# A change to a kernel

A Trainium2 kernel in raw Bass. Each change is traced through the code before it is run; then its result is given, and at the end why.

## The kernel

This version passes the check below. Parts that the changes do not touch are left out, as marked.

~~~python
import itertools
from contextlib import ExitStack, contextmanager
import numpy as np
import concourse.bass as bass
from concourse import mybir
P = 128
F32 = mybir.dt.float32
I32 = mybir.dt.int32
ALU = mybir.AluOpType
ACT = mybir.ActivationFunctionType
AXX = mybir.AxisListType.X
BIG = 1e30
EPS = 1e-5
OFF_TABLE = 65536.0
STEPS = 6
class Stage:
    count = 0
    def __init__(self, nc):
        self.nc, self.sems, self.ctx = nc, [], ExitStack()
# ... lines 20 to 23 left out
    def sb(self, name, shape, dt=F32, n=None):
        if n is None:
            return self.ctx.enter_context(self.nc.sbuf_tensor(self.tag + name, shape, dt))
        return [self.ctx.enter_context(self.nc.sbuf_tensor(f"{self.tag}{name}{i}", shape, dt)) for i in range(n)]
    def ps(self, name, n):
        return [self.ctx.enter_context(self.nc.psum_tensor(f"{self.tag}{name}{i}", [P, 512], F32)) for i in range(n)]
    def sem(self, name, n=None):
        got = [self.nc.alloc_semaphore(self.tag + (name if n is None else f"{name}{i}")) for i in range(n or 1)]
        self.sems += got
        return got[0] if n is None else got
# ... lines 34 to 38 left out
def upto(sems, u, j, back=0, inc=1):
    n = len(sems)
    assert back <= n
    return sems[(u - back) % n], (j + 1 if u >= back else j + 0) * inc
class Chain:
    def __init__(self, eng, sem, per=None, turn=0):
        self.eng, self.sem, self.per = eng, sem, per
        self.base, self.k = (0 if per is None else turn * per), 0
# ... lines 47 to 49 left out
    def wait(self):
        self.eng.wait_ge(self.sem, self.base + self.k)
    def close(self):
        assert self.k == self.per, (self.k, self.per)
def heads(ap, h):
    return ap.rearrange("p (h j) -> p h j", h=h)
def col(ap, t):
    return ap[:, bass.ds(t, 1)]
def tile_of(tab, t):
    return tab[bass.ds(t, 1)].rearrange("o p d -> (o p) d")
class Net:
    def __init__(self, nc, a, ctx, edge_ctx):
        self.nc, self.a = nc, a
        self.N, self.D = a["x"].shape
        self.T = T = a["key_rows"].shape[0]
        self.R = R = T * P
        self.H, self.DE = 8, a["edge_attr_t"].shape[0]
        D, H = self.D, self.H
        self.C = C = D // P
        assert T % 4 == 0 and T <= P and C == 2 and self.N < OFF_TABLE
# ... lines 70 to 76 stand in the diff
        self.msg = dram("msg", [T, P, D])
        self.x3 = dram("x3", [T, P, D])
        self.h = dram("h", [2 * R, D])
        self.h2 = dram("h2", [2 * R, D])
        self.eq_tab = dram("eq_tab", [T, P, P])
        self.ends = dram("ends", [T, 2, D])
        self.rep = dram("rep", [self.N, 1], I32)
        sb = lambda name, shape, dt=F32: ctx.enter_context(nc.sbuf_tensor(name, shape, dt))
# ... lines 85 to 89 left out
        self.c12 = sb("c12", [P, D])
        self.col_names = ["b1", "bm1", "b_in"]
        self.cols = sb("cols", [P, 3, C])
        self.ident = sb("ident", [P, P])
        self.ones = sb("ones", [P, P])
        self.neg_half = sb("neg_half", [P, 8])
        self.index = sb("index", [P, T, 4], I32)
        self.upper = sb("upper", [T, T])
        self.table_row = sb("table_row", [P, T], I32)
# ... lines 99 to 104 stand in the diff
        self.w1x = sb("w1x", [P, C, D + 2 * H])
        self.w1s = sb("w1s", [P, C, D + H])
        self.w2 = sb("w2", [P, C, D])
        self.w_qv = sb("w_qv", [P, C, 2 * D])
        self.w_k = sb("w_k", [P, C, D])
# ... lines 110 to 114 left out
        self.att2 = sb("att2", [P, 2, D])
# ... lines 116 to 132 left out
        self.dots2 = sb("dots2", [P, 3, T])
        self.b1_dot = sb("b1_dot", [P, 1])
        self.scores = sb("scores", [P, 3 * H, T])
        self.passed = nc.alloc_semaphore("waits_passed")
def hold(net, eng, sem, value):
    eng.wait_ge(sem, value)
    eng.sem_inc(net.passed, 1)
class Segments:
    def __init__(self, net, st):
        T, H = net.T, net.H
        self.net, self.T = net, T
# ... lines 144 to 146 left out
        self.ends = st.sb("seg_ends", [T, 2, H])
        self.cross = st.sb("seg_cross", [T, 2, H])
        self.ask = st.sem("seg_ask")
        self.got = st.sem("seg_got")
        self.bank = st.ps("seg_bank", 4)
        self.asked = 0
        self.given = 0
    def cross_pe(self, pe, n, is_max):
        T, net, nc, bank = self.T, self.net, self.net.nc, self.bank
# ... lines 156 to 173 left out
        T, net, nc, m = self.T, self.net, self.net.nc, n * P
        V = nc.vector
# ... lines 176 to 196 left out
        T, net, nc, m = self.T, self.net, self.net.nc, n * P
        V = nc.vector
# ... lines 199 to 227 left out
def setup(net):
    nc, a, T, D, H, C, N, R = net.nc, net.a, net.T, net.D, net.H, net.C, net.N, net.R
    with Stage(nc) as st:
        key_in_i = st.sb("key_in_i", [P, T], I32)
        key_int = st.sb("key_int", [T, P + 1], I32)
# ... lines 233 to 247 left out
        loaded = st.sem("loaded")
# ... lines 249 to 258 left out
        chain = st.sem("dve_chain")
# ... lines 260 to 266 left out
        bank = st.ps("setup_bank", 4)
        block = st.ctx.enter_context(nc.Block())
# ... lines 269 to 282 left out
        def _(sp):
            with nc.allow_non_contiguous_dma("three biases as columns, once"):
                for dst, src in loads:
                    sp.dma_start(dst, src).then_inc(loaded, 16)
# ... lines 287 to 335 left out
        def _(act):
            act.wait_ge(transposed, 1)
            for m in range(C):
                mv = nc.scalar.activation(w1t[:, m, :], bank[m][:, 0:D], ACT.Copy)
            mv.then_inc(w1t_ready, 1)
            act.wait_ge(transposed, 2)
            for c in range(C):
                mv = nc.scalar.activation(net.w12[:, c, :], bank[2 + c][:, 0:D], ACT.Copy)
            mv.then_inc(w12_ready, 1)
        @block.vector
        def _(dve):
# ... lines 347 to 380 left out
            for k in range(2):
# ... lines 382 to 387 left out
                V.tensor_copy(net.att2[:, k, :], bank[1][:, 0:D]).then_inc(v_used, 1)
            dve.wait_ge(v_used, 2)
            ch.wait()
            ch(V.tensor_tensor(prod[:], net.att2[:, 0, :], net.att2[:, 1, :], ALU.add))
            ch.wait()
            ch(V.tensor_tensor(prod[:], prod[:], net.bc["b1"][:], ALU.mult))
            ch.wait()
# ... lines 395 to 400 stand in the diff
            ch(V.tensor_copy(pos_row[:], pos_row_i[:]))
            ch.wait()
            ch(V.tensor_scalar(diag[:, 0, :], net.ident[0:T, 0:T], key[:, 1:2], None, ALU.mult))
            ch(V.tensor_scalar(diag[:, 1, :], net.ident[0:T, 0:T], key[:, P - 1:P], None, ALU.mult))
            ch.wait()
            dve.sem_inc(diag_ready, 1)
            same = heads(net.same[:], H)
            ch(V.tensor_tensor(same[:, :, 2:P], key[:, 2:P].unsqueeze(1).broadcast_to([T, H, P - 2]),
                               key[:, 1:P - 1].unsqueeze(1).broadcast_to([T, H, P - 2]), ALU.is_equal))
# ... lines 410 to 454 left out
def ln_stats(net, dve, chain, j, S, ready, parts, var, slots=None):
    V = net.nc.vector
    slots = range(len(chain)) if slots is None else slots
# ... lines 458 to 474 left out
def dev_shift(net, gp, s, n, dev, shift, value):
    inv_dev(net, s, n).then_inc(dev, 1)
    hold(net, gp, dev, value)
    net.nc.gpsimd.tensor_tensor(s[:, 12:12 + n], s[:, 8:8 + n], s[:, 20:20 + n], ALU.mult).then_inc(shift, 1)
def normed_act(net, out, x, s, i):
    return net.nc.scalar.activation(out, x, ACT.Identity, bias=s[:, 12 + i:13 + i], scale=s[:, 20 + i:21 + i])
# ... lines 481 to 491 left out
def rows2(net, tab, t, i):
    return tab[bass.ds(t * P + i * net.R, P), :]
def keys_of(net, t):
    return net.a["key_out"][bass.ds(t, 1), :].broadcast_to([P, P])
def gather(net, out, table, index):
    return net.nc.gpsimd.indirect_dma_start(out, None, table, bass.IndirectOffsetOnAxis(index, 0))
class Unmet:
    G, POWERS, POWERED = 2, 4, 8
    def __init__(self, net, ctx, tag, units):
        nc = net.nc
        self.net, self.nc, self.D, self.C, self.N, self.tag, self.ctx = net, nc, net.D, net.C, net.N, tag, ctx
        self.rows = self.G * P
        self.units = units
        G, C, D = self.G, net.C, net.D
        self.U = self.sb("u", [P, G, D], 2)
# ... lines 507 to 510 left out
        self.S = self.sb("small", [P, 48], 2)
        self.projected, self.u_ready, self.var1_ready, self.scales_in, self.scaled = (
            self.sem(n) for n in ("projected", "u_ready", "var1_ready", "scales_in", "scaled"))
# ... lines 514 to 518 left out
    def sb(self, name, shape, n=None):
        if n is None:
            return self.ctx.enter_context(self.nc.sbuf_tensor(f"{self.tag}_{name}", shape, F32))
        return [self.ctx.enter_context(self.nc.sbuf_tensor(f"{self.tag}_{name}{i}", shape, F32)) for i in range(n)]
    def sem(self, name):
        return self.nc.alloc_semaphore(f"{self.tag}_{name}")
# ... lines 525 to 528 left out
    def past(eng, sem, value):
        if not isinstance(value, int) or value > 0:
            eng.wait_ge(sem, value)
    def transpose(self, pe, j, u):
        pe.wait_ge(self.x3_ready, j * 2 + (u + 1))
        self.past(pe, self.x3t_ready, j * 2 + u)
        for c in range(self.C):
            for g in range(self.G):
                mm = self.nc.tensor.transpose(self.tp[:, (2 * c + g) * P:(2 * c + g + 1) * P], self.X3[u][:, g, c * P:(c + 1) * P], self.net.ident[:])
        mm.then_inc(self.x3t_made, 1)
# ... lines 539 to 554 left out
        V, s = self.nc.vector, self.S[u]
# ... lines 556 to 559 left out
        V = self.nc.vector
        ch = Chain(dve, self.z_chain, 6, j * 2 + u)
# ... lines 562 to 570 left out
        V, s = self.nc.vector, self.S[u]
# ... lines 572 to 599 left out
        G, C, D = self.G, net.C, net.D
        self.XT = self.sb("xt", [P, C, G * P], 2)
# ... lines 602 to 604 left out
        self.stored = [self.sem(f"stored{u}") for u in range(2)]
# ... lines 606 to 609 left out
        self.pr, self.tp, self.hd, self.op = pr, tp, hd, op
# ... lines 611 to 614 left out
    def load(self, sp, j, u):
        self.past(sp, self.projected, j * 2 + (u - 1))
        row = self.first_row(j, u)
        sp.dma_start(self.XT[u][:], self.net.a["x_t"][:, bass.ds(row, self.rows)].rearrange("(c p) n -> p c n", p=P)).then_inc(self.xt_in[u], 16)
    def store(self, sp, j, u):
        sp.wait_ge(self.o_ready, j * 2 + (u + 1))
        if isinstance(j, int) and 2 * j + u == self.units - 1:
            sp.wait_ge(self.stored[1 - u], (j + 1) * 16)
        row = self.first_row(j, u)
        sp.dma_start(self.net.a["out"][bass.ds(row, self.rows), :].rearrange("(g p) d -> p g d", p=P), self.W[u][:]).then_inc(self.stored[u], 16)
# ... lines 625 to 669 left out
        V = self.nc.vector
# ... lines 671 to 749 left out
class Sources(Unmet):
    POWERS, POWERED = 6, 44
    def __init__(self, net, ctx):
        super().__init__(net, ctx, "s", net.T // 2)
        G, D = self.G, net.D
# ... lines 755 to 759 left out
        self.x1_out, self.x2_out, self.h_out = ([self.sem(f"{n}_stored{u}") for u in range(2)] for n in ("x1", "x2", "h"))
# ... lines 761 to 763 left out
        self.tp, self.hh = tp, hh
# ... lines 765 to 775 left out
        net, D = self.net, self.D
# ... lines 777 to 801 left out
        V, s = self.nc.vector, self.S[u]
# ... lines 803 to 806 left out
def project1(net):
    nc, a, D, C, T, H, R = net.nc, net.a, net.D, net.C, net.T, net.H, net.R
    NX, NH, AHEAD = 6, 4, 4
    with Stage(nc) as st:
        src = Sources(net, st.ctx)
        X = st.sb("a_x", [P, 2, D], n=NX)
        XT = st.sb("a_xt", [P, 4, P], n=2)
# ... lines 814 to 816 left out
        EQ = st.sb("a_equal", [P, P], n=NH)
        KI = st.sb("a_key_in", [P, T])
        got, k_in, hs_out, hd_out, eq_out = (st.sem(f"a_{n}", m) for n, m in (
            ("gathered", NX), ("keys_loaded", NH), ("hs_stored", NH), ("hd_stored", NH), ("equal_stored", NH)))
        tp_made, xt_ready, projected_d, projected_s, projected, hs_ready, hd_ready, eq_made, ki_ready = (st.sem(f"a_{n}") for n in (
            "transposed", "xt_ready", "projected_d", "projected_s", "projected", "hs_ready", "hd_ready", "equal_made", "key_in_ready"))
        hds, hss = (st.ps(f"a_ps_{n}", 2) for n in ("d", "s"))
        tps, prs = st.ps("a_ps", 2)
        src.banks(*st.ps("a_ps_rows", 2))
        TURNS = src.units + 5
        past = src.past
        block = st.ctx.enter_context(nc.Block())
# ... lines 829 to 863 left out
            def get(t):
                if t < T:
                    past(gp, tp_made, t - NX + 1)
                    for i in range(2):
                        gather(net, X[t % NX][:, i, :], a["x"], net.index[:, t, i:i + 1]).then_inc(got[t % NX], 16)
# ... lines 869 to 958 left out
            def equal(t):
                if t < T:
                    dve.wait_ge(k_in[t % NH], 16 * (t // NH + 1))
                    past(dve, eq_out[t % NH], 16 * (t // NH))
                    V.tensor_scalar(EQ[t % NH][:], KO[t % NH][:], KI[:, t:t + 1], None, ALU.is_equal).then_inc(eq_made, 1)
# ... lines 964 to 985 left out
def softmax(net, layer):
    nc, T, H = net.nc, net.T, net.H
# ... lines 988 to 990 left out
    with Stage(nc) as st:
        L = st.sb("sm_logits", [T, H * P])
        S = st.sb("sm_own", [T, H * P])
# ... lines 994 to 996 left out
        bank = st.ps("sm_bank", 4)
        rows_ready, rows_moved, exp_ask, exp_done, w_ready, cols_ready, chain = (st.sem(f"sm_{x}") for x in (
            "rows_ready", "rows_moved", "exp_ask", "exp_done", "weights_ready", "cols_ready", "dve_chain"))
        reps_out = st.sem("sm_reps_stored")
        srcs = [(L, h) for h in range(n)] + ([(S, h) for h in range(n)] if own else [])
        block = st.ctx.enter_context(nc.Block())
# ... lines 1003 to 1046 left out
        def _(dve):
# ... lines 1048 to 1083 left out
                ch(V.tensor_scalar(W[:, 0:m], W[:, 0:m], 1e-16, None, ALU.add))
            else:
                ch(V.tensor_scalar(W[:, 0:m], W[:, 0:m], 1e-16, None, ALU.max))
            ch.wait()
            ch(V.reciprocal(W[:, 0:m], W[:, 0:m]))
            ch.wait()
# ... lines 1090 to 1095 stand in the diff
            @block.gpsimd
            def _(gp):
                for t in range(T):
                    nc.gpsimd.indirect_dma_start(net.rep, bass.IndirectOffsetOnAxis(net.index[:, t, 2:3], 0), net.index[:, t, 3:4], None,
                                                 bounds_check=net.N - 1, oob_is_err=False).then_inc(reps_out, 16)
                gp.wait_ge(reps_out, 16 * T)
class Tiles:
    def __init__(self, net, st, n):
        self.net, self.n, self.w = net, n, net.D // 2
        self.keys = st.sb("keys_out", [P, P], I32, n=n)
        self.eq = st.sb("equal", [P, P], n=n)
        self.msg = st.sb("messages", [P, net.D], n=n)
        assert n * self.w <= 512
        self.pair = st.ctx.enter_context(net.nc.psum_tensor(st.tag + "sum_banks", [P, 2, 512], F32))
        self.summed = [st.sem(f"summed_{s}_", n) for s in range(2)]
        self.msg_ready = [st.sem(f"msg_ready_{s}_", n) for s in range(2)]
        self.first_carry = st.sem("first_carry")
    def half(self, s, u, rows=P):
        return self.pair[0:rows, s, u * self.w:(u + 1) * self.w]
    def total(self, u):
        return self.pair[:, :, u * self.w:(u + 1) * self.w]
    def halves(self, ap):
        return ap.rearrange("p (s w) -> p s w", s=2)
    def start(self, dve):
        for s in range(2):
            self.net.nc.vector.memset(self.half(s, self.n - 1, 1), 0.0).then_inc(self.first_carry, 1)
        dve.wait_ge(self.first_carry, 2)
    def equal(self, dve, u, j):
        net = self.net
        dve.wait_ge(*upto(self.summed[1], u, j, back=self.n))
        return net.nc.vector.tensor_scalar(self.eq[u][:], self.keys[u][:], col(net.key_in, j * self.n + u), None, ALU.is_equal)
    def carry(self, dve, u, j):
        for s in range(2):
            dve.wait_ge(*upto(self.summed[s], u, j, back=1))
            self.net.nc.vector.tensor_copy(self.msg[u][0:1, s * self.w:(s + 1) * self.w],
                                           self.half(s, (u - 1) % self.n, 1)).then_inc(self.msg_ready[s][u], 1)
    def sum_pe(self, pe, u, j):
        for s in range(2):
            pe.wait_ge(*upto(self.msg_ready[s], u, j))
            self.net.nc.tensor.matmul(self.half(s, u), self.eq[u][:], self.msg[u][:, s * self.w:(s + 1) * self.w],
                                      start=True, stop=True).then_inc(self.summed[s][u], 1)
def following(n, j, u):
    return (j, u + 1) if u + 1 < n else (j + 1, 0)
def turns_ahead(eng, turns, first, turn):
    first(0)
    with eng.Fori(0, turns - 1) as j:
        turn(j, True)
    turn(turns - 1, False)
def weighted(net, out, x, k, n, t):
    return net.nc.vector.tensor_tensor(heads(out, n), heads(x, n),
                                       net.scores[:, k:k + n, bass.ds(t, 1)].broadcast_to([P, n, net.D // n]), ALU.mult)
def gat1(net):
    nc, a, D, T, H = net.nc, net.a, net.D, net.T, net.H
    U, TURNS = 4, T // 4
    with Stage(nc) as st:
        ti = Tiles(net, st, n=U)
        X = st.sb("b_x", [P, 2, D], n=U)
        A = st.sb("b_own", [P, D], n=U)
        O = st.sb("b_out", [P, D], n=U)
        J = st.sb("b_junk", [P, 2, D], n=U)
        d2 = st.sb("b_dots", [P, 2], n=U)
        x_in, k_in, wx, aux, o_dst, dots, done, stored = (st.sem(f"b_{n}", U) for n in (
            "x_loaded", "keys_loaded", "weighted", "own_weighted", "out_ready", "dots_ready", "tile_done", "stored"))
        is_dst = st.sb("b_is_dst", [P, T])
        behind = st.sb("b_behind", [P, T])
        reps_in, rows = st.sem("b_reps_loaded"), st.sem("b_rows_chain")
        block = st.ctx.enter_context(nc.Block())
        @block.gpsimd
        def _(gp):
            for t in range(T):
                gather(net, net.rep_i[:, t:t + 1], net.rep, net.index[:, t, 0:1]).then_inc(reps_in, 16)
        @block.sync
        def _(sp):
            def load(j, u):
                sp.wait_ge(*upto(aux, u, j, back=U))
                sp.dma_start(X[u][:, 0, :], rows2(net, net.out1, j * U + u, 1)).then_inc(x_in[u], 16)
                sp.dma_start(X[u][:, 1, :], tile_of(net.proj_dst, j * U + u)).then_inc(x_in[u], 16)
                sp.dma_start(ti.keys[u][:], keys_of(net, j * U + u)).then_inc(k_in[u], 16)
# ... lines 1174 to 1185 left out
        def _(pe):
            with pe.Fori(0, TURNS) as j:
                for u in range(U):
                    ti.sum_pe(pe, u, j)
        @block.vector
        def _(dve):
            V = nc.vector
            ti.start(dve)
            def messages(j):
# ... lines 1195 to 1204 left out
            def turn(j, more):
                dve.wait_ge(*upto(ti.summed[1], U - 1, j))
                for u in range(U):
                    dve.wait_ge(*upto(aux, u, j))
                    dve.wait_ge(*upto(stored, u, j, back=U, inc=16))
                    V.tensor_tensor(ti.halves(O[u][:]), ti.total(u), ti.halves(A[u][:]), ALU.add).then_inc(o_dst[u], 1)
                if more:
                    messages(j + 1)
                for u in range(U):
# ... lines 1214 to 1218 left out
                    dve.wait_ge(*upto(dots, u, j, inc=2))
                    V.tensor_copy(net.dots2[:, 1:3, bass.ds(t, 1)], d2[u][:].unsqueeze(2)).then_inc(done[u], 1)
# ... lines 1221 to 1224 left out
            ch(V.tensor_scalar(behind[:], net.pos[:], float(net.R), None, ALU.add))
# ... lines 1226 to 1229 left out
            ch.wait()
            ch(V.tensor_tensor(net.src_rep[:], net.src_rep[:], is_dst[:], ALU.mult))
            ch.wait()
            ch(V.tensor_tensor(net.src_rep[:], net.src_rep[:], behind[:], ALU.add))
            ch.wait()
# ... lines 1235 to 1386 stand in the diff
    with Stage(nc) as st:
        X = st.sb("e_x", [P, 2, D], n=U)
        I = st.sb("e_i", [P, 2], I32, n=U)
        XT = st.sb("e_xt", [P, 4, P], n=2)
        KV = st.sb("e_k", [P, D], n=2)
        QK = st.sb("e_qk", [P, D], n=2)
        QV = st.sb("e_qv", [P, 2, D], n=2)
        bias = st.sb("e_bias", [P, 3, D])
        bias_in = st.sem("e_bias_loaded")
        biased = st.sem("e_biased", U)
        idx, got, tp, xt, pr, kv, qk, sc, stored = (st.sem(f"e_{n}", U) for n in (
            "index_ready", "gathered", "transposed", "xt_ready", "projected", "kv_ready", "product_ready", "scored", "stored"))
        tps, qvs, kps = (st.ps(f"e_ps_{n}", 2) for n in ("t", "qv", "k"))
        block = st.ctx.enter_context(nc.Block())
        @block.sync
        def _(sp):
            for k, name in enumerate(("bq", "bv", "bk")):
                sp.dma_start(bias[:, k, :], net.a[name].partition_broadcast(P)).then_inc(bias_in, 16)
            with sp.Fori(0, TURNS) as j:
                for u in range(U):
                    sp.wait_ge(*upto(biased, u, j, inc=2))
                    sp.dma_start(tile_of(net.v_edge, j * U + u), QV[u % 2][:, 1, :]).then_inc(stored[u], 16)
            for u in range(U):
                sp.wait_ge(stored[u], 16 * TURNS)
# ... lines 1411 to 1421 left out
        def _(pe):
# ... lines 1423 to 1429 left out
            def project(j, u):
# ... lines 1431 to 1439 left out
            def turn(j, more):
                for u in range(U):
                    if more or u + 1 < U:
                        transposes(*following(U, j, u))
                    project(j, u)
# ... lines 1445 to 1447 left out
            def move(j, u):
                b = u % 2
                act.wait_ge(*upto(tp, u, j))
                act.wait_ge(*upto(pr, u, j, back=2))
                nc.scalar.activation(XT[b][:].rearrange("p k e -> p (k e)"), tps[b][:, :], ACT.Copy).then_inc(xt[u], 1)
# ... lines 1453 to 1457 left out
            def turn(j, more):
                for u in range(U):
                    if more or u + 1 < U:
                        move(*following(U, j, u))
                    keys_values(j, u)
# ... lines 1463 to 1482 left out
def attend(net):
    nc, D, T, H = net.nc, net.D, net.T, net.H
    U, TURNS = 4, T // 4
    with Stage(nc) as st:
        ti = Tiles(net, st, n=U)
        VE = st.sb("f_v", [P, D], n=U)
        X = st.sb("f_x", [P, D], n=U)
        Y = st.sb("f_y", [P, D], n=U)
        O = st.sb("f_o", [P, D], n=U)
        S = st.sb("f_small", [P, 64], n=U)
        x_in, wx, y_ready, var, dev, x2_ready, stored, chain = (st.sem(f"f_{n}", U) for n in (
            "loaded", "weighted", "y_ready", "var_ready", "dev_ready", "x2_ready", "stored", "dve_chain"))
        shift = st.sem("f_shift_ready", U)
        m_in = st.sem("f_messages_loaded", U)
        block = st.ctx.enter_context(nc.Block())
        @block.sync
        def _(sp):
            def load(j, u):
                t = j * U + u
                hold(net, sp, *upto(ti.summed[1], u, j, back=U))
                sp.dma_start(VE[u][:], tile_of(net.v_edge, t)).then_inc(m_in[u], 16)
                sp.dma_start(ti.keys[u][:], keys_of(net, t)).then_inc(m_in[u], 16)
            def load_x(j, u):
                t = j * U + u
                hold(net, sp, *upto(y_ready, u, j, back=U))
                sp.dma_start(X[u][:], rows2(net, net.x1, t, 0)).then_inc(x_in[u], 16)
# ... lines 1509 to 1524 left out
        def _(gp):
            with gp.Fori(0, TURNS) as j:
                for u in range(U):
                    hold(net, gp, *upto(var, u, j))
                    dev_shift(net, gp, S[u], 1, dev[u], shift[u], upto(dev, u, j)[1])
        @block.tensor
        def _(pe):
            with pe.Fori(0, TURNS) as j:
                for u in range(U):
                    ti.sum_pe(pe, u, j)
# ... lines 1535 to 1555 left out
def mlp(net):
    nc, a, D, C, T, R, DE = net.nc, net.a, net.D, net.C, net.T, net.R, net.DE
    G, NB = 2, 3
    N = T // G
    with Stage(nc) as st:
        X = st.sb("g_x", [P, G, D], n=NB)
        A = st.sb("g_attr", [DE + 1, G * P], n=NB)
        EQ = st.sb("g_equal", [P, G, P], n=NB)
        X2 = st.sb("g_x2", [P, G, D], n=NB)
        XT = st.sb("g_xt", [P, C, G * P], n=2)
        RL = st.sb("g_relu", [P, C, G * P])
# ... lines 1567 to 1569 left out
        Y = st.sb("g_y", [P, G, D], n=2)
        B = st.sb("g_x2_biased", [P, G, D], n=2)
        Z = st.sb("g_z", [P, G, D], n=2)
# ... lines 1573 to 1576 left out
        S = st.sb("g_small", [P, 48], n=2)
        EF = st.sb("g_ends", [T, 2, D])
        bias = st.sb("g_bias", [P, 2, D])
        got, attr_in, eq_in, x2_in = (st.sem(f"g_{n}", NB) for n in ("gathered", "attr_loaded", "eq_loaded", "x2_loaded"))
        ends_out, x3_out, h_out = (st.sem(f"g_{n}", 2) for n in ("ends_stored", "x3_stored", "h_stored"))
# ... lines 1582 to 1590 left out
        def rows(k):
            return (P, G) if k < N else (T, 1)
# ... lines 1593 to 1607 left out
            def store_ends(k):
                if 0 <= k < N:
                    sp.wait_ge(y_ready, k + 1)
                    sp.dma_start(net.ends[k * G:(k + 1) * G, :, :].rearrange("g r d -> r g d"), Y[k % 2][0:2, :, :]).then_inc(ends_out[k % 2], 16)
# ... lines 1612 to 1908 left out
def diffuse(net):
    nc, D, T, R = net.nc, net.D, net.T, net.R
    tabs = [net.h, net.h2]
    NM, NY, AHEAD, CHUNK = 10, 5, 8, 10
# ... lines 1913 to 1941 left out
            def store(s, t):
                q = s * T + t
                sp.wait_ge(added, nth(s, t))
                sp.dma_start(tabs[(s + 1) % 2][t * P:(t + 1) * P, :], Y[q % NY][:]).then_inc(stored[q % NY], 16)
# ... lines 1946 to 2053 left out
def output(net, tab):
    nc, a, D, C, T, N = net.nc, net.a, net.D, net.C, net.T, net.N
    U, TURNS = 4, T // 4
    with Stage(nc) as st:
# ... lines 2058 to 2063 left out
        S = st.sb("j_small", [P, 64], n=U)
# ... lines 2065 to 2078 left out
        def _(gp):
            with gp.Fori(0, TURNS) as j:
# ... lines 2081 to 2083 left out
                for u in range(U):
# ... lines 2085 to 2088 left out
                    nc.gpsimd.indirect_dma_start(a["out"], bass.IndirectOffsetOnAxis(I[u][:], 0), O[u][:], None,
                                                 bounds_check=N - 1, oob_is_err=False).then_inc(stored[u], 16)
# ... lines 2091 to 2093 left out
        def _(pe):
            with pe.Fori(0, TURNS) as j:
# ... lines 2096 to 2101 left out
                for u in range(U):
# ... lines 2103 to 2106 left out
                    mm.then_inc(pr[u], 1)
        @block.scalar
        def _(act):
            with act.Fori(0, TURNS) as j:
                for u in range(U):
                    act.wait_ge(*upto(tp, u, j))
                    act.wait_ge(*upto(pr, u, j, back=U))
                    nc.scalar.activation(XT[u][:].rearrange("p k e -> p (k e)"), tps[u][:, 0:D], ACT.Copy).then_inc(xt[u], 1)
        @block.vector
        def _(dve):
            V = nc.vector
            with dve.Fori(0, TURNS) as j:
                for u in range(U):
                    dve.wait_ge(*upto(x_in, u, j, inc=16))
                    V.tensor_tensor(X[u][:], X[u][:], net.bc["b_out"][:], ALU.add).then_inc(xb[u], 1)
                for u in range(U):
                    dve.wait_ge(*upto(pr, u, j))
                    dve.wait_ge(*upto(xb, u, j))
                    V.tensor_tensor(Y[u][:], prs[u][:, 0:D], X[u][:], ALU.add).then_inc(y_ready[u], 1)
                ln_stats(net, dve, chain, j, S, lambda u: dve.wait_ge(*upto(y_ready, u, j)), lambda u: [Y[u][:]], var)
                for u in range(U):
                    dve.wait_ge(*upto(dev, u, j))
                    dve.wait_ge(*upto(stored, u, j, back=U, inc=16))
                    normed(net, O[u][:], Y[u][:], S[u], 0).then_inc(o_ready[u], 1)
def build(nc, a):
    with ExitStack() as ctx:
        with ExitStack() as edge_ctx:
            net = Net(nc, a, ctx, edge_ctx)
            setup(net)
# ... lines 2136 to 2144 stand in the diff
            mlp(net)
        tab = diffuse(net)
        output(net, tab)
def layouts(x, src, dst, edge_attr):
    N, E = x.shape[0], src.shape[0]
# ... lines 2150 to 2152 left out
    tiles = lambda v, fill: np.concatenate([v, np.full(pad, fill, v.dtype)]).reshape(T, P - 1)
    key = tiles(dst, N)
# ... lines 2155 to 2157 left out
    index = np.stack([slot(tiles(src, 0)).T, slot(tiles(dst, 0)).T], axis=2)
# ... lines 2159 to 2194 left out
~~~

## The check

Each version is built for the chip and then run in the instruction-level simulator with its race detector on. The run must end, and the outputs must be finite and agree with the reference within bounds. A version can fail by a data race, a semaphore race, a deadlock, NaN or inf, wrong values, a read of memory that it has not written, or a refusal by the build. The simulator fills memory that was never written with NaN and refuses most reads of bytes that still belong to an earlier tile.

## Change 1, to the kernel above

~~~diff
--- before.py
+++ after.py
@@ -70,7 +70,6 @@
         dram = lambda name, shape, dt=F32: nc.dram_tensor(name, shape, dt).ap()
         self.proj_dst = dram("proj_dst", [T, P, D])
         self.out1 = dram("out1", [2 * R, D])
-        self.out1_src = dram("out1_src", [T, P, D])
         self.x1 = dram("x1", [2 * R, D])
         self.v_edge = dram("v_edge", [T, P, D])
         self.x2 = dram("x2", [2 * R, D])
@@ -99,6 +98,7 @@
         self.inv_deg = sb("inv_deg", [P, T])
         self.bound_row = sb("bound_row", [T, 1], I32)
         self.first_row = sb("first_row", [T, 1], I32)
+        self.bound_node = sb("bound_node", [T, 1], I32)
         self.real = sb("real", [P, 1])
         sb = lambda name, shape, dt=F32: edge_ctx.enter_context(nc.sbuf_tensor(name, shape, dt))
         self.bc.update({n: sb(f"{n}_bc", [P, D]) for n in self.bc_names[3:]})
@@ -395,6 +395,7 @@
             ch(V.tensor_reduce(net.b1_dot[:], prod[:], AXX, ALU.add))
             ch(V.tensor_copy(net.key_in[:], key_in_i[:]))
             ch(V.tensor_copy(key[:], key_int[:]))
+            ch(V.tensor_copy(net.bound_node[:], key_int[:, 1:2]))
             ch(V.tensor_copy(net.pos[:], pos_i[:]))
             ch(V.tensor_copy(net.index[:, :, 3], pos_i[:]))
             ch(V.tensor_scalar(net.real[:], net.ident[:, 0:1], -1.0, 1.0, ALU.mult, ALU.add))
@@ -1090,6 +1091,8 @@
             ch(V.tensor_tensor(L[:, 0:m], L[:, 0:m], W[:, 0:m], ALU.mult))
             if own:
                 ch(V.tensor_tensor(S[:, 0:m], S[:, 0:m], W[:, 0:m], ALU.mult))
+                ch.wait()
+                ch(V.memset(heads(S[:, 0:m], n)[:, :, 0:1], 0.0))
             ch.wait()
             dve.sem_inc(w_ready, 1)
         if layer == 1:
@@ -1235,152 +1238,222 @@
             ch(V.tensor_copy(net.table_row[:], net.src_rep[:]))
 def gather_out1(net):
     nc, D, T = net.nc, net.D, net.T
-    NX = 10
+    CHUNK = 10
     with Stage(nc) as st:
-        X = st.sb("c_x", [P, D], n=NX)
         J = st.sb("c_junk", [P, D], n=2)
-        got, out = st.sem("c_gathered", NX), st.sem("c_spilled", NX)
+        got = st.sem("c_gathered", T // CHUNK)
         dot = st.sem("c_dot_ready")
+        assert T % CHUNK == 0
         past = Unmet.past
+        block = st.ctx.enter_context(nc.Block())
+        @block.gpsimd
+        def _(gp):
+            for t in range(T):
+                gather(net, net.out1_src[:, t, :], net.out1, net.table_row[:, t:t + 1]).then_inc(got[t % CHUNK], 16)
+        @block.vector
+        def _(dve):
+            for t in range(T):
+                dve.wait_ge(got[t % CHUNK], 16 * (t // CHUNK + 1))
+                past(dve, dot, t - 1)
+                nc.vector.tensor_tensor_reduce(J[t % 2][:], net.out1_src[:, t, :], net.att2[:, 0, :], 1.0, 0.0, ALU.mult, ALU.add,
+                                               net.dots2[:, 0, t:t + 1]).then_inc(dot, 1)
+def gat2(net):
+    nc, a, D, C, T, R = net.nc, net.a, net.D, net.C, net.T, net.R
+    G, NB = 2, 3
+    N = T // G
+    with Stage(nc) as st:
+        EQ = st.sb("d_equal", [P, G, P], n=NB)
+        O = st.sb("d_out1", [P, G, D], n=NB)
+        X = st.sb("d_x", [P, G, D], n=NB)
+        A = st.sb("d_agg", [P, G, D], n=2)
+        XT = st.sb("d_xt", [P, C, G * P], n=2)
+        Y = st.sb("d_y", [P, G, D], n=3)
+        S = st.sb("d_small", [P, 32], n=2)
+        EF = st.sb("d_ends", [T, 2, D])
+        eq_in, o_in, x_in = (st.sem(f"d_{n}", NB) for n in ("eq_loaded", "out1_loaded", "x_gathered"))
+        ends_out, stored = (st.sem(f"d_{n}", m) for n, m in (("ends_stored", 2), ("x1_stored", 3)))
+        (ends_in, scattered, cleared, weighted_ready, summed, agg_ready, b_ready, tp_made, xt_ready, projected, y_ready, chain, var, dev, shift, x1_ready) = (
+            st.sem(f"d_{n}") for n in ("ends_loaded", "scattered", "x_cleared", "weighted", "summed", "agg_ready", "x_biased", "transposed", "xt_ready",
+                                       "projected", "y_ready", "dve_chain", "var_ready", "dev_ready", "shift_ready", "x1_ready"))
+        sums, tps, prs = (st.ps(f"d_ps_{n}", 2) for n in ("sums", "t", "p"))
+        TURNS = N + 5
+        past = Unmet.past
+        tiles = lambda tab, k: tab[k * G * P:(k + 1) * G * P, :].rearrange("(g p) d -> p g d", p=P)
+        two = lambda bank: bank[:, :].rearrange("p (g d) -> p g d", g=G)
+        def rows(k):
+            return (P, G) if k < N else (T, 1)
         block = st.ctx.enter_context(nc.Block())
         @block.sync
         def _(sp):
-            for t in range(T):
-                sp.wait_ge(got[t % NX], 16 * (t // NX + 1))
-                sp.dma_start(net.out1_src[t, :, :], X[t % NX][:]).then_inc(out[t % NX], 16)
-            for n in range(NX):
-                sp.wait_ge(out[n], 16 * (T // NX))
+            def load(k):
+                if k < N:
+                    past(sp, summed, k - NB + 1)
+                    sp.dma_start(EQ[k % NB][:], net.eq_tab[k * G:(k + 1) * G, :, :].rearrange("g p e -> p g e")).then_inc(eq_in[k % NB], 16)
+                    past(sp, agg_ready, k - NB + 1)
+                    sp.dma_start(O[k % NB][:], tiles(net.out1, k)).then_inc(o_in[k % NB], 16)
+            def store_ends(k):
+                if 0 <= k < N:
+                    sp.wait_ge(agg_ready, k + 1)
+                    sp.dma_start(net.ends[k * G:(k + 1) * G, :, :].rearrange("g r d -> r g d"), A[k % 2][0:2, :, :]).then_inc(ends_out[k % 2], 16)
+            def store(k):
+                if 0 <= k < N:
+                    sp.wait_ge(x1_ready, k + 1)
+                    sp.dma_start(tiles(net.x1, k), Y[k % 3][:]).then_inc(stored[k % 3], 16)
+            for k in range(2):
+                load(k)
+            for i in range(TURNS):
+                load(i + 2)
+                store_ends(i - 1)
+                if i == N:
+                    for u in range(2):
+                        sp.wait_ge(ends_out[u], 16 * (N // 2))
+                    sp.dma_start(EF[:], net.ends[:, :, :]).then_inc(ends_in, 16)
+                store(i - 4)
         @block.gpsimd
         def _(gp):
-            for t in range(T):
-                past(gp, dot, t - NX + 1)
-                past(gp, out[t % NX], 16 * (t // NX))
-                gather(net, X[t % NX][:], net.out1, net.table_row[:, t:t + 1]).then_inc(got[t % NX], 16)
-        @block.vector
-        def _(dve):
-            for t in range(T):
-                dve.wait_ge(got[t % NX], 16 * (t // NX + 1))
-                past(dve, dot, t - 1)
-                nc.vector.tensor_tensor_reduce(J[t % 2][:], X[t % NX][:], net.att2[:, 0, :], 1.0, 0.0, ALU.mult, ALU.add,
-                                               net.dots2[:, 0, t:t + 1]).then_inc(dot, 1)
-def gat2(net):
-    nc, a, D, C, T = net.nc, net.a, net.D, net.C, net.T
-    U, TURNS = 4, T // 4
-    with Stage(nc) as st:
-        ti = Tiles(net, st, n=U)
-        XS = st.sb("d_src", [P, D], n=U)
-        X = st.sb("d_x", [P, D], n=U)
-        I = st.sb("d_i", [P, 1], I32, n=U)
-        O = st.sb("d_out1", [P, D], n=U)
-        A = st.sb("d_agg", [P, D], n=U)
-        XT = st.sb("d_xt", [P, C, P], n=U)
-        Y = st.sb("d_y", [P, D], n=U)
-        S = st.sb("d_small", [P, 64], n=U)
-        x_in, xb, wx, agg, tp, xt, pr, y_ready, var, dev, x1_ready, stored, chain = (st.sem(f"d_{n}", U) for n in (
-            "loaded", "x_biased", "weighted", "agg_ready", "transposed", "xt_ready", "projected", "y_ready", "var_ready", "dev_ready",
-            "x1_ready", "stored", "dve_chain"))
-        tps, prs = (st.ps(f"d_ps_{n}", 2) for n in ("t", "p"))
-        shift = st.sem("d_shift_ready", U)
-        m_in = st.sem("d_messages_loaded", U)
-        idx, o_in = st.sem("d_index_ready", U), st.sem("d_out1_loaded", U)
-        block = st.ctx.enter_context(nc.Block())
-        @block.sync
-        def _(sp):
-            def load(j, u):
-                t = j * U + u
-                hold(net, sp, *upto(ti.summed[1], u, j, back=U))
-                sp.dma_start(XS[u][:], tile_of(net.out1_src, t)).then_inc(m_in[u], 16)
-                sp.dma_start(ti.keys[u][:], keys_of(net, t)).then_inc(m_in[u], 16)
-            def load_x(j, u):
-                t = j * U + u
-                hold(net, sp, *upto(agg, u, j, back=U))
-                sp.dma_start(O[u][:], rows2(net, net.out1, t, 0)).then_inc(o_in[u], 16)
-            with sp.Fori(0, TURNS) as j:
-                for part in (load, load_x):
-                    for u in range(U):
-                        part(j, u)
-        @block.gpsimd
-        def _(gp):
-            with gp.Fori(0, TURNS) as j:
-                for u in range(U):
-                    hold(net, gp, *upto(y_ready, u, j, back=U))
-                    nc.gpsimd.tensor_copy(I[u][:], net.index[:, bass.ds(j * U + u, 1), 1]).then_inc(idx[u], 1)
-                    hold(net, gp, *upto(idx, u, j))
-                    gather(net, X[u][:], a["x"], I[u][:]).then_inc(x_in[u], 16)
-                for u in range(U):
-                    hold(net, gp, *upto(x_in, u, j, inc=16))
-                    nc.gpsimd.tensor_tensor(X[u][:], X[u][:], net.c12[:], ALU.add).then_inc(xb[u], 1)
-                for u in range(U):
-                    hold(net, gp, *upto(var, u, j))
-                    dev_shift(net, gp, S[u], 1, dev[u], shift[u], upto(dev, u, j)[1])
+            def get(k):
+                if k <= N:
+                    past(gp, y_ready, k - NB + 1)
+                if k < N:
+                    for g in range(G):
+                        t = k * G + g
+                        gather(net, X[k % NB][:, g, :], a["x"], net.index[:, t, 1:2]).then_inc(x_in[k % NB], 16)
+                if k == N:
+                    nc.gpsimd.memset(X[k % NB][0:T, 0, :], 0.0).then_inc(cleared, 1)
+                    gp.wait_ge(cleared, 1)
+                    nc.gpsimd.indirect_dma_start(X[k % NB][0:T, 0, :], None, a["x"], bass.IndirectOffsetOnAxis(net.bound_node[:, 0:1], 0),
+                                                 bounds_check=net.N - 1, oob_is_err=False).then_inc(x_in[k % NB], 16)
+            def power(k):
+                if 0 <= k <= N:
+                    p, w = rows(k)
+                    s = S[k % 2]
+                    gp.wait_ge(var, k + 1)
+                    nc.gpsimd.tensor_tensor(s[0:p, 20:20 + w], s[0:p, 16:16 + w], net.neg_half[0:p, 0:w], ALU.pow).then_inc(dev, 1)
+                    gp.wait_ge(dev, k + 1)
+                    nc.gpsimd.tensor_tensor(s[0:p, 22:22 + w], s[0:p, 18:18 + w], s[0:p, 20:20 + w], ALU.mult).then_inc(shift, 1)
+            for k in range(2):
+                get(k)
+            for i in range(TURNS):
+                power(i - 3)
+                get(i + 2)
+            gp.wait_ge(x1_ready, N + 1)
+            for u in range(3):
+                gp.wait_ge(stored[u], 16 * len(range(u, N, 3)))
+            for k, index in enumerate((net.bound_row, net.first_row)):
+                nc.gpsimd.indirect_dma_start(net.x1, bass.IndirectOffsetOnAxis(index[:, 0:1], 0), Y[N % 3][0:T, 0, :], None,
+                                             bounds_check=2 * R - 1, oob_is_err=False).then_inc(scattered, 16)
+                gp.wait_ge(scattered, 16 * (k + 1))
         @block.tensor
         def _(pe):
-            def sums(j):
-                for u in range(U):
-                    ti.sum_pe(pe, u, j)
-            def turn(j, more):
-                for u in range(U):
-                    transposes(j, u)
-                    if u:
-                        project(j, u - 1)
-                project(j, U - 1)
-                if more:
-                    sums(j + 1)
-            def transposes(j, u):
-                pe.wait_ge(*upto(agg, u, j))
-                pe.wait_ge(*upto(xt, u, j, back=2))
-                for c in range(C):
-                    mm = nc.tensor.transpose(tps[u % 2][:, c * P:(c + 1) * P], A[u][:, c * P:(c + 1) * P], net.ident[:])
-                mm.then_inc(tp[u], 1)
-            def project(j, u):
-                pe.wait_ge(*upto(xt, u, j))
-                pe.wait_ge(*upto(y_ready, u, j, back=2))
-                for c in range(C):
-                    mm = nc.tensor.matmul(prs[u % 2][:, 0:D], XT[u][:, c, :], net.w2[:, c, :], start=c == 0, stop=c == C - 1)
-                mm.then_inc(pr[u], 1)
-            turns_ahead(pe, TURNS, sums, turn)
+            def total(k):
+                if k <= N:
+                    past(pe, agg_ready, k - 1)
+                    if k == N:
+                        pe.wait_ge(ends_in, 16)
+                        nc.tensor.matmul(sums[k % 2][0:T, 0:D], net.upper[:], EF[:, 0, :], start=True, stop=True).then_inc(summed, 1)
+                    else:
+                        pe.wait_ge(weighted_ready, k + 1)
+                        for g in range(G):
+                            mm = nc.tensor.matmul(sums[k % 2][:, g * D:(g + 1) * D], EQ[k % NB][:, g, :], net.out1_src[:, k * G + g, :], start=True, stop=True)
+                        mm.then_inc(summed, 1)
+            def transposes(k):
+                if 0 <= k <= N:
+                    p, w = rows(k)
+                    pe.wait_ge(agg_ready, k + 1)
+                    past(pe, xt_ready, k - 1)
+                    for c in range(C):
+                        for g in range(w):
+                            mm = nc.tensor.transpose(tps[k % 2][:, (c * G + g) * P:(c * G + g) * P + p], A[k % 2][0:p, g, c * P:(c + 1) * P], net.ident[0:p, 0:p])
+                    mm.then_inc(tp_made, 1)
+            def project(k):
+                if 0 <= k <= N:
+                    p, w = rows(k)
+                    pe.wait_ge(xt_ready, k + 1)
+                    past(pe, y_ready, k - 1)
+                    for g in range(w):
+                        for c in range(C):
+                            mm = nc.tensor.matmul(prs[k % 2][0:p, g * D:(g + 1) * D], XT[k % 2][:, c, g * P:g * P + p], net.w2[:, c, :], start=c == 0, stop=c == C - 1)
+                    mm.then_inc(projected, 1)
+            for i in range(TURNS):
+                transposes(i - 1)
+                project(i - 2)
+                total(i)
         @block.scalar
         def _(act):
-            with act.Fori(0, TURNS) as j:
-                for u in range(U):
-                    act.wait_ge(*upto(tp, u, j))
-                    act.wait_ge(*upto(pr, u, j, back=U))
-                    nc.scalar.activation(XT[u][:].rearrange("p k e -> p (k e)"), tps[u % 2][:, 0:D], ACT.Copy).then_inc(xt[u], 1)
-                for u in range(U):
-                    act.wait_ge(*upto(shift, u, j))
-                    normed_act(net, Y[u][:], Y[u][:], S[u], 0).then_inc(x1_ready[u], 1)
-                    act.wait_ge(*upto(x1_ready, u, j))
-                    act.dma_start(rows2(net, net.x1, j * U + u, 0), Y[u][:]).then_inc(stored[u], 16)
-            for u in range(U):
-                act.wait_ge(stored[u], 16 * TURNS)
+            def move(k):
+                if 0 <= k <= N:
+                    act.wait_ge(tp_made, k + 1)
+                    past(act, projected, k - 1)
+                    e = G * P if k < N else T
+                    bank = tps[k % 2][:, :].rearrange("p (c e) -> p c e", c=C)
+                    nc.scalar.activation(XT[k % 2][:, :, 0:e], bank[:, :, 0:e], ACT.Copy).then_inc(xt_ready, 1)
+            def norm(k):
+                if 0 <= k <= N:
+                    p, w = rows(k)
+                    act.wait_ge(shift, k + 1)
+                    for g in range(w):
+                        mv = nc.scalar.activation(Y[k % 3][0:p, g, :], Y[k % 3][0:p, g, :], ACT.Identity, bias=S[k % 2][0:p, 22 + g:23 + g],
+                                                  scale=S[k % 2][0:p, 20 + g:21 + g])
+                    mv.then_inc(x1_ready, 1)
+            for i in range(TURNS):
+                move(i - 1)
+                norm(i - 4)
         @block.vector
         def _(dve):
             V = nc.vector
-            ti.start(dve)
-            def messages(j):
-                for u in range(U):
-                    t = j * U + u
-                    dve.wait_ge(*upto(m_in, u, j, inc=32))
-                    ti.equal(dve, u, j)
-                    weighted(net, ti.msg[u][:], XS[u][:], 0, 1, t).then_inc(wx[u], 1)
-                    dve.wait_ge(*upto(wx, u, j))
-                    ti.carry(dve, u, j)
-            def turn(j, more):
-                dve.wait_ge(*upto(ti.summed[1], U - 1, j))
-                for u in range(U):
-                    dve.wait_ge(*upto(o_in, u, j, inc=16))
-                    dve.wait_ge(*upto(tp, u, j, back=U))
-                    t = j * U + u
-                    V.scalar_tensor_tensor(ti.halves(A[u][:]), ti.halves(O[u][:]), net.scores[:, 1, bass.ds(t, 1)], ti.total(u), ALU.mult, ALU.add).then_inc(agg[u], 1)
-                for u in range(U):
-                    dve.wait_ge(*upto(pr, u, j))
-                    dve.wait_ge(*upto(xb, u, j))
-                    dve.wait_ge(*upto(stored, u, j, back=U, inc=16))
-                    V.tensor_tensor(Y[u][:], prs[u % 2][:, 0:D], X[u][:], ALU.add).then_inc(y_ready[u], 1)
-                    ln_stats(net, dve, chain, j, S, lambda u: dve.wait_ge(*upto(y_ready, u, j)), lambda u: [Y[u][:]], var, slots=[u])
-                if more:
-                    messages(j + 1)
-            turns_ahead(dve, TURNS, messages, turn)
+            def weigh(k):
+                if k < N:
+                    dve.wait_ge(eq_in[k % NB], 16 * (k // NB + 1))
+                    for g in range(G):
+                        t = k * G + g
+                        wt = V.tensor_scalar(EQ[k % NB][:, g, :], EQ[k % NB][:, g, :], net.scores[:, 0, t:t + 1], None, ALU.mult)
+                    wt.then_inc(weighted_ready, 1)
+            def aggregate(k):
+                if 0 <= k <= N:
+                    dve.wait_ge(summed, k + 1)
+                    past(dve, tp_made, k - 1)
+                    past(dve, ends_out[k % 2], 16 * (k // 2))
+                    if k == N:
+                        V.tensor_tensor(A[k % 2][0:T, 0, :], sums[k % 2][0:T, 0:D], EF[:, 1, :], ALU.add).then_inc(agg_ready, 1)
+                    else:
+                        dve.wait_ge(o_in[k % NB], 16 * (k // NB + 1))
+                        for g in range(G):
+                            t = k * G + g
+                            ag = V.scalar_tensor_tensor(A[k % 2][:, g, :], O[k % NB][:, g, :], net.scores[:, 1, t:t + 1], sums[k % 2][:, g * D:(g + 1) * D],
+                                                        ALU.mult, ALU.add)
+                        ag.then_inc(agg_ready, 1)
+            def bias(k):
+                if 0 <= k <= N:
+                    p, w = rows(k)
+                    dve.wait_ge(x_in[k % NB], 32 * (k // NB + 1) if k < N else 32 * (N // NB) + 16)
+                    V.tensor_tensor(X[k % NB][0:p, 0:w, :], X[k % NB][0:p, 0:w, :], net.c12[0:p, :].unsqueeze(1).broadcast_to([p, w, D]),
+                                    ALU.add).then_inc(b_ready, 1)
+            def join(k):
+                if 0 <= k <= N:
+                    p, w = rows(k)
+                    s, y = S[k % 2], Y[k % 3]
+                    ch = Chain(dve, chain, 2 * w + 1, 0)
+                    ch.base = k * (2 * G + 1)
+                    dve.wait_ge(projected, k + 1)
+                    dve.wait_ge(b_ready, k + 1)
+                    past(dve, stored[k % 3], 16 * (k // 3))
+                    V.tensor_tensor(y[0:p, 0:w, :], two(prs[k % 2])[0:p, 0:w, :], X[k % NB][0:p, 0:w, :], ALU.add).then_inc(y_ready, 1)
+                    dve.wait_ge(y_ready, k + 1)
+                    past(dve, x1_ready, k - 1)
+                    for g in range(w):
+                        ch(V.bn_stats(s[0:p, 6 * g:6 * g + 6], y[0:p, g, :]))
+                    ch.wait()
+                    for g in range(w):
+                        ch(V.bn_aggr(s[0:p, 12 + 2 * g:14 + 2 * g], s[0:p, 6 * g:6 * g + 6]))
+                    ch.wait()
+                    ch(V.tensor_scalar(s[0:p, 18:18 + w], s[0:p, 12:12 + 2 * w:2], -1.0, None, ALU.mult))
+                    V.tensor_scalar(s[0:p, 16:16 + w], s[0:p, 13:13 + 2 * w:2][:, 0:w], EPS, None, ALU.add).then_inc(var, 1)
+                    ch.close()
+            for i in range(TURNS):
+                weigh(i)
+                aggregate(i - 1)
+                bias(i - 2)
+                join(i - 3)
 def project_qkv(net):
     nc, D, C, T, H = net.nc, net.D, net.C, net.T, net.H
     U, TURNS = 4, T // 4
@@ -2136,9 +2209,10 @@
             project1(net)
             softmax(net, 1)
             gat1(net)
-            gather_out1(net)
-            softmax(net, 2)
-            gat2(net)
+            with nc.sbuf_tensor("out1_src", [P, net.T, net.D], F32) as net.out1_src:
+                gather_out1(net)
+                softmax(net, 2)
+                gat2(net)
             project_qkv(net)
             softmax(net, 3)
             attend(net)
~~~

### Trace

1. The diff, hunk by hunk.
   - `Net`: the DRAM table `out1_src` is removed.
   - `Net`: SBUF `bound_node` [T,1] int32 is added, and setup fills it from `key_int[:, 1:2]`.
   - `softmax`: in `own` cases, column 0 of each head of `S` is set to 0.
   - `gather_out1`: the ring `X`, the `out` semaphores, the sync block and gpsimd's two `past` waits go. Gathers land in SBUF `net.out1_src[:, t, :]`. `got` has `T // CHUNK` semaphores and is indexed by `t % CHUNK`.
   - `gat2`: rewritten as an unrolled pipeline over pairs of tiles, with 6 PSUM banks, `eq_tab`, `ends`, `bound_row` and `first_row`.
   - `build`: `out1_src` becomes an SBUF tensor [P,T,D] around three stages.

2. `bound_node`. The copy stands among chained ops after the load of `key_int`, beside `ch(V.tensor_copy(key[:], key_int[:]))`, which reads the same source. int32 to int32 is exact. It is first read in a later stage. Padding keys equal N, and the `bounds_check=net.N - 1` gather skips them after a memset that is waited for with `cleared`. Closed.

3. Softmax memset. `ch.wait()` stands between the multiply on `S` and the memset, and another precedes `dve.sem_inc(w_ready, 1)`. The writes are ordered. By value, row 0 of `A` then holds the tile's partial sum without the own term and row 1 keeps the own term, which suits `upper.T @ EF[:,0] + EF[:,1]`. Which layers set `own`, and how row 0 of the first layer is used, is in lines left out.

4. Space. With D = 256, `out1_src` takes T KiB per partition, at most 128. The `gat2` stage takes 3+6+6+4+4+6+2 = 31 KiB plus small tiles. The persistent total is partly left out and cannot be formed. PSUM has 2+2+2 = 6 banks, within 8. No refusal is shown.

5. `gat2` buffers. `EQ` slot k%3 is reloaded after `summed` k-2, which is total(k-3). `O` waits `agg_ready` k-2. `X` waits `y_ready` k-2. `sums` waits `agg_ready` k-1, `tps` waits `xt_ready` k-1, `prs` waits `y_ready` k-1, `XT` waits `projected` k-1, and `A` waits `tp_made` k-1 plus `ends_out[k % 2]` at 16*(k//2). Each count names the last user of the slot. For k=0..2 the values are at most 0 where no earlier user exists, so `past` skips them.

6. The last trip, k=N. N = T/2 is even. `x_in[N % 3]` has had N//3 pairs, so 32*(N//3)+16 is its full count. `ends_out` reaches 16*(N//2) on both. `EF` is read by VectorE after `summed` N+1, which TensorE gives only after `ends_in`. The scatters wait `x1_ready` N+1 and every `stored`. The chain starts at 5N and makes 3 increments, with `per` = 2*1+1, so `close` holds.

7. Can the pipeline lock? In turn i gpsimd needs `var` i-2 from VectorE's turn i, then `y_ready` i from turn i+2. VectorE's turns i+1 and i+2 need at most `get(i)`, issued in gpsimd turn i-2, and `x1_ready` i-2, which rests on `power(i-3)`, issued before `get(i+2)`. Sync's `load(i+2)` needs `agg_ready` i, given in VectorE's turn i before weigh(i+2). No cycle appears.

8. PSUM values. Each half of `sums` is one matmul with `start=True`, and `prs` finishes g=0 before g=1 starts. A cleared bit of a finished half changes no data, as the Trainium skill's PSUM page says `first_mm` clears bits only. Operands fit: the [128,2,256] sum is 512 fp32, and `scalar_tensor_tensor` has one PSUM tensor input.

9. `gather_out1`, semaphore count. `got` has T//10 entries and indices run 0..9. With T = 100 there are exactly 10. With T of 20 to 80 the index at t = T//10 would leave the list. T is not printed; `assert T % CHUNK == 0` and `T % 4 == 0` leave multiples of 20 up to 120. Indexing a list of `T // CHUNK` by `t % CHUNK` works at T = 100 or 120, so a small T remains a possible refusal.

10. `gather_out1`, gpsimd. The loop is
    `gather(net, net.out1_src[:, t, :], ...).then_inc(got[t % CHUNK], 16)`
    with no wait at all. The destinations differ, so data buffers do not collide. The semaphore is shared: t=0, 10, 20, ..., 90 all add to `got[0]`. VectorE waits `got[0]` >= 16 at t=0, >= 32 at t=10, >= 160 at t=90.
    Question: does anything keep gather 10 from adding to `got[0]` before gather 0 has landed? The old code had `past(gp, dot, t - NX + 1)`: gather 10 needed `dot` >= 1, which came after VectorE's wait on gather 0 had passed. It also had `past(gp, out[t % NX], ...)`. Both are gone, and no other wait stands in the block.

11. Meaning on the chip. The Trainium skill's page "DMA: Bandwidth & Descriptors" says that each of the 16 engines adds its own 1 as it finishes, that two DMAs in flight sharing one semaphore can fill each other's count, and that the same queue does not order their completion. So `got[0]` can reach 16 with, say, 14 parts of gather 0 and 2 of gather 10. VectorE's read of `out1_src[:, 0, :]` may then precede its last bytes. The wait at t=0 can be met by different increments. Only the final wait on each semaphore covers a full total. The same holds in the middle: t=55 waits `got[5]` >= 96 while gathers 65 to 95 may be in flight.

12. Comparison. The rep scatters also share one semaphore, but are waited for only at 16*T, the full total. In `gat2`, the two gathers on `x_in[k % NB]` are waited for together at a multiple of 32, and the next pair on that slot follows `y_ready`. Only `gather_out1` has partial counts with later increments unordered.

13. Weighing. The new pipeline in `gat2` traces clean. The shared `got` semaphores have intermediate waits with no order against later increments, independent of timing, so a race detector should meet this in `gather_out1`, before `gat2` runs. The same fault implies a possible data race on `out1_src`, but the ambiguous wait is its direct form. An out-of-range index at a smaller T would come earlier, at build, but rests on a T that is not printed. The forecast is a semaphore race.

Verdict before the run: it fails with a semaphore race (chance of passing: 7 in 100).

### Result

The version failed with a semaphore race.

~~~text
SemaphoreRace: DVE (I-9777) waits for semaphore $124 s5_c_gathered0 >= 16, which can be met by Pool (I-9476) (incremented it to 16) and also by Pool (I-9506) (incremented it to 32): on hardware the wait may pass after either.
~~~

## Trying a fix

Step 10 found it: DVE's wait for `s5_c_gathered0` >= 16 counts gather 0, Pool I-9476, while I-9506, gather 10, raises the same semaphore to 32 unordered. Every wait must count all increments of its semaphore, so index by chunk and wait for the chunk's full total.

~~~diff
--- before.py
+++ after.py
@@ -1250,9 +1250,9 @@
         def _(gp):
             for t in range(T):
-                gather(net, net.out1_src[:, t, :], net.out1, net.table_row[:, t:t + 1]).then_inc(got[t % CHUNK], 16)
+                gather(net, net.out1_src[:, t, :], net.out1, net.table_row[:, t:t + 1]).then_inc(got[t // CHUNK], 16)
         @block.vector
         def _(dve):
             for t in range(T):
-                dve.wait_ge(got[t % CHUNK], 16 * (t // CHUNK + 1))
+                dve.wait_ge(got[t // CHUNK], 16 * CHUNK)
                 past(dve, dot, t - 1)
                 nc.vector.tensor_tensor_reduce(J[t % 2][:], net.out1_src[:, t, :], net.att2[:, 0, :], 1.0, 0.0, ALU.mult, ALU.add,
~~~

Each semaphore now receives exactly ten gathers, 160 in all, and every wait on it asks for 160, so no increment is left uncounted and all ten destinations have landed. The indices run to `T // CHUNK - 1`, which fits the list for any T the assert admits. Gathers wait for nothing, so no deadlock arises. The remaining risk is the rewritten `gat2`, never yet reached, above all the weight of row 0, which rests on left-out softmax lines. Chance of passing: 80 in 100.

The patched version passed the check.

The run confirms that the semaphore race is gone and `gat2` passes; it was not run on a chip. The patch cures the fault, and the reduce gives up starting before its chunk's ten gathers land. "Every wait must count all increments of its semaphore" is too strong: an uncounted increment is safe when it is ordered after the wait or after the increments that the wait counts. The other hunks passed together, so none is proven alone.

## Why change 1 failed

For a wait for at least a count, an increment that it did not count is safe when it is ordered after the wait or after the increments that the wait counted; one of equal size that is ordered after neither can stand in for a counted one. The message and the Trainium skill's DMA page carry this: engines post their increments separately, so two DMAs in flight on one semaphore can fill each other's count.

Before the change, `past(gp, dot, t - NX + 1)` gave the first of these orders. It went when the ring became separate SBUF columns, but it had also guarded the semaphore.

A chip would be exposed too: the reduce could read `out1_src` bytes that have not landed. That harm is not run.

The trace in hindsight. The forecast of a semaphore race was right, and steps 10 and 11 decided it. Recounted: t=90 waits for 160, t=55 waits for 96, the `gat2` buffers come to 31 KiB, and the chain makes 3 increments at k=N.

The failing version already closed the doubt of step 9: it was built and reached the simulator with indices 0 to 9, so the list had at least ten entries and T is 100 or 120. That the version builds also settles the space total of step 4 as a fit, though the persistent part stays in lines left out. In the patched version the data race that step 13 called possible is closed by the wait for the chunk's full total. The pass bears out the `gat2` trace for this input. Step 3 left the other layers' use of `own` to lines left out, and the pass shows only that the values agree.

To carry over. When a ring of buffers becomes one slot per transfer and its reuse waits are deleted, check whether the DMA semaphores are still shared with intermediate waits, because the deleted wait may also have kept a later transfer's increments out of an earlier wait.
